# Causal attention with zeroed masked scores plus a gated token-mixing branch

A Trainium2 kernel in raw Bass, and a series of changes to it. Each change is traced through the code, then its result is given.

A token stage normalises and projects the tokens, and stores the high and low fp32r parts of q and k, the padded values and a gated branch in DRAM. The attention stage then walks eight groups of four heads. `q_op` and `k_op` hold two groups in two halves, which the sync engine refills. For each group the tensor engine writes score tiles into the three banks of `ps_s`, the scalar engine takes their exponentials into `probs`, GpSimd masks the diagonal blocks, and the tensor engine sums the weighted values in `ps_o`. Score pieces in `ps_m`, reduced by the vector engine into `part_max`, give `row_max` ahead of use; masked keys count with score 0, so the maximum has a floor of 0 except for the last query. Hand-counted semaphores, several of them with an initial credit, order everything.

## The inputs

The reference program's inputs, by name, type and shape:

~~~text
L0_attn_x: float32 [2, 2048, 256]
L0_attn_w_in: float32 [768, 256]
L0_attn_w_out: float32 [256, 256]
L0_ffn_W_r: float32 [256, 256]
L0_ffn_W_k: float32 [256, 256]
L0_ffn_W_v: float32 [256, 256]
L0_ffn_mu_r: float32 [256]
L0_ffn_mu_k: float32 [256]
~~~

## The kernel

This version passes the check below. Parts that the changes do not touch are left out, as marked.

~~~python
from contextlib import ExitStack
import concourse.bass as bass
from concourse import mybir
F32 = mybir.dt.float32
BF16 = mybir.dt.bfloat16
F32R = mybir.dt.float32r
ALU = mybir.AluOpType
ACT = mybir.ActivationFunctionType
AX_X = mybir.AxisListType.X
P = 128
B, T, C = 2, 2048, 256
H, HD = 16, 16
SCALE = 0.25
EPS = 1e-5
CC = C // P
CH = 512
NCH = T // CH
SUB = CH // P
NT = T // P
GH = 4
NG = H // GH
HW = 32
NEG = -1e30
LOWEST = -3e38
Q_PARTS = (0, 1, 0)
K_PARTS = (0, 0, 1)
ROWS = HD * len(Q_PARTS)
SHIFT_PARTS = 2
KROWS = ROWS + SHIFT_PARTS
HALF = 64
HEAD_AT = (0, 2, 1, 3)
PIECE0 = [SUB * (GH // 2) * u * (u + 1) // 2 for u in range(NCH + 1)]
PIECES = PIECE0[NCH]
AHEAD_FROM = 17
HALVES = 2
TOKEN_STEPS = 12
PIECES_FROM = TOKEN_STEPS + 8
PIECES_UNTIL = B * NCH * TOKEN_STEPS - 2
WEIGHT_AT = {(3, 3): 0, (3, 10): 1, (1, 2): 2, (2, 8): 3}
SV_AT = {(3, 2): 0, (3, 4): 1, (3, 7): 2, (3, 9): 3}
FIRST_SV_AT = {(0, 0): 0, (0, 1): 1, (0, 2): 2, (0, 3): 3}
MAX_STEPS = 4
NORM_STEPS = 4
LAG = 2
NORM_AT = GH * LAG + 1
KT0 = [SUB * u * (u + 1) // 2 for u in range(NCH + 1)]
KTILES = KT0[NCH]
SLOTS = KTILES * GH
OUT_AT = {**{(2, 8 + k): k for k in range(4)}, **{(3, k): 4 + k for k in range(16)}}
OUTS = B * NT
DIAGS = 8
OUT_CHUNKS = len(OUT_AT) // SUB
ORING = 4
PRING = 16
SRING = 3
MRING = 2
MBANKS = 2 * MRING
def piece(f):
    u = max(v for v in range(NCH) if PIECE0[v] <= f)
    js, pc = divmod(f - PIECE0[u], u + 1)
    j, s = divmod(js, SUB)
    return u, j, s, pc, (CH if pc < u else P * (s + 1))
def key_tiles(u):
    return SUB * (u + 1)
def first_query(u, kt):
    return P * max(0, kt - SUB * u)
def spread_pieces():
    halves = [(u, kt, half) for u in range(NCH) for kt in range(key_tiles(u)) for half in range(HALVES)]
    return {halves[(AHEAD_FROM * HALVES + f) % PIECES]: [f] for f in range(PIECES)}
SPREAD = spread_pieces()
HEAD_START = sum(len(SPREAD[u, kt, half]) for u, kt, half in SPREAD if KT0[u] + kt >= AHEAD_FROM)
def pieces_at(u, kt, half):
    return SPREAD[u, kt, half], KT0[u] + kt >= AHEAD_FROM
def score_uses(first, last):
    uses = []
    for u in range(NCH):
        for kt in range(key_tiles(u)):
            uses += [("scores", (KT0[u] + kt) * GH + at) for at in range(GH // 2)]
            if first and (u, kt) in FIRST_SV_AT:
                uses.append(("own suffix", FIRST_SV_AT[u, kt]))
            if (u, kt) in SV_AT and not last:
                uses.append(("suffix", SV_AT[u, kt]))
            uses += [("scores", (KT0[u] + kt) * GH + at) for at in range(GH // 2, GH)]
    return uses
def bank_of(what, which, G):
    first, last = G == 0, G == B * NG - 1
    before = sum(len(score_uses(g == 0, False)) for g in range(G))
    return (before + score_uses(first, last).index((what, which))) % SRING
def rows_of(h, rows):
    return slice(h // 2 * HALF, h // 2 * HALF + rows)
def pieces_beside_tokens(n, step):
    def until(at):
        return HEAD_START * min(max(0, at - PIECES_FROM), PIECES_UNTIL - PIECES_FROM) // (PIECES_UNTIL - PIECES_FROM)
    return range(until(n * TOKEN_STEPS + step), until(n * TOKEN_STEPS + step + 1))
def build(nc, x, w_in_t, w_r_t, w_k_t, w_v_t, w_out_t, mu_rk, out):
    parts_d = nc.dram_tensor("parts_d", [2, 2 * B, C, T], F32, kind="Internal").ap()
    vpad_d = nc.dram_tensor("vpad_d", [B * NG, P, NT, GH * HW], F32, kind="Internal").ap()
    ffn_d = nc.dram_tensor("ffn_d", [B * T, C], F32, kind="Internal").ap()
    with ExitStack() as whole:
        ident = whole.enter_context(nc.sbuf_tensor("ident", [P, P], F32))
        w_out_sb = whole.enter_context(nc.sbuf_tensor("w_out_sb", [P, CC, C], F32))
        consts_ready = whole.enter_context(nc.semaphore("consts_ready"))
# ... lines 103 to 107 left out
        with ExitStack() as ctx:
            attn_t = ctx.enter_context(nc.sbuf_tensor("attn_t", [P, B * CC, T], F32))
            stage_attention(nc, block, ops, stores, ident, attn_t, ffn_d, w_out_sb, out)
class Stores:
    CREDIT = 16
    PARTS = 2 * 2 * 16
    FREE = 2
    def __init__(self, nc, ctx):
        def sem(name):
            return ctx.enter_context(nc.semaphore(name))
        self.parts_stored = [sem("parts_stored0"), sem("parts_stored1")]
        self.v_stored = [sem("v_stored0"), sem("v_stored1")]
        self.ffn_stored = [sem("ffn_stored0"), sem("ffn_stored1")]
        self.gated_ready = sem("gated_ready")
    def parts_and_values(self, engine):
        for i in range(2):
            engine.wait_ge(self.parts_stored[i], self.CREDIT + NCH * self.PARTS)
            engine.wait_ge(self.v_stored[i], self.CREDIT + NCH * SUB * 16)
    def ffn(self, engine):
        for i in range(2):
            engine.wait_ge(self.ffn_stored[i], self.CREDIT + NCH * 16)
    def gates(self, engine):
        engine.wait_ge(self.gated_ready, self.FREE + B * NCH * 2)
class Operands:
    def __init__(self, nc, ctx, parts_d, vpad_d):
        def sb(name, shape, dt=F32):
            return ctx.enter_context(nc.sbuf_tensor(name, shape, dt))
        def sem(name):
            return ctx.enter_context(nc.semaphore(name))
        self.LOADS = len(Q_PARTS) * 2 * 16
        self.q_op = sb("q_op", [P, 2, GH // 2, T], F32R)
        self.k_op = sb("k_op", [P, 2, GH // 2, T], F32R)
        self.v_sb = sb("v_sb", [P, 2, NT, GH * HW])
        self.after = sb("after", [P, NT, GH, HD])
        self.v_after = sb("v_after", [P, 2, NT, GH * HW])
        self.keys_after = sb("keys_after", [P, P])
        self.ones = sb("ones", [P, P])
        self.mask = sb("mask", [P, P])
        self.part_max = sb("part_max", [P, NCH, GH * SUB, NCH + 1])
        self.floor = sb("floor", [P, 2])
        self.row_max = sb("row_max", [P, NCH, GH, SUB])
        self.shift = sb("shift", [P, NCH, SUB, SHIFT_PARTS, GH])
        self.shift_t = sb("shift_t", [P, 2, HW])
        self.consts_set, self.consts_made = sem("consts_set"), sem("consts_made")
        self.q_loaded = [sem("q_loaded0"), sem("q_loaded1")]
        self.k_loaded = [sem("k_loaded0"), sem("k_loaded1")]
        self.v_loaded = [sem("v_loaded0"), sem("v_loaded1")]
        self.piece_ready, self.piece_reduced = sem("piece_ready"), sem("piece_reduced")
        self.max_ready = sem("max_ready")
        self.hi_ready, self.shift_ready = sem("shift_hi_ready"), sem("shift_ready")
        self.after_ready = sem("after_ready")
        self.ones_placed = sem("ones_placed")
        self.chunk_loaded = [sem(f"chunk_loaded{c}") for c in range(NCH)]
# ... lines 161 to 163 left out
        self.shift_d = nc.dram_tensor("shift_d", [2, SHIFT_PARTS, 2, GH // 2, CH], F32, kind="Internal").ap()
        self.parts_in = parts_d.rearrange("r (z b) (cc g e j d) t -> r z (b cc) g e d j t", b=B, cc=CC, g=2, e=2, j=GH // 2)
        self.v_in = vpad_d.rearrange("(i g) p t f -> i g p t f", g=2)
    def set_constants(self, pool):
        pool.memset(self.ones[:], 1.0).then_inc(self.consts_set, 1)
        pool.memset(self.mask[:], 0.0).then_inc(self.consts_set, 1)
        pool.memset(self.floor[:], 0.0).then_inc(self.consts_set, 1)
        pool.memset(self.part_max[:], 0.0).then_inc(self.consts_set, 1)
        pool.memset(self.after[:, NT - 1], 0.0).then_inc(self.consts_set, 1)
        pool.wait_ge(self.consts_set, 5)
        pool.affine_select(out=self.keys_after[:], in_=self.ones[:], compare_op=ALU.is_gt, fill=0.0, base=0,
                           pattern=[[-1, P]], channel_multiplier=1).then_inc(self.consts_made, 1)
        pool.affine_select(out=self.mask[:], in_=self.mask[:], compare_op=ALU.is_ge, fill=NEG, base=0,
                           pattern=[[-1, P]], channel_multiplier=1).then_inc(self.consts_made, 1)
        pool.wait_ge(self.consts_made, 2)
        pool.affine_select(out=self.floor[:], in_=self.floor[:], compare_op=ALU.not_equal, fill=LOWEST,
                           base=-(P - 1), pattern=[[0, 2]], channel_multiplier=1).then_inc(self.consts_made, 1)
        for half in range(2):
            counts = self.v_after[:, half].rearrange("p t (h w) -> p t h w", w=HW)[:, :, :, HD:HW]
            pool.iota(counts, pattern=[[-P, NT], [0, GH], [0, HW - HD]], base=T - 1, channel_multiplier=-1,
                      allow_small_or_imprecise_dtypes=True).then_inc(self.consts_made, 1)
    def place_ones(self, sp):
        sp.wait_ge(self.consts_set, 5)
        for e in range(2):
            rows = self.k_op[e * HALF + ROWS:e * HALF + KROWS].rearrange("r p j (n w) -> r (p j n) w", w=P).bitcast(F32)
            sp.dma_start(rows, self.ones[0:SHIFT_PARTS].unsqueeze(1).broadcast_to([SHIFT_PARTS, GH * NT, P])).then_inc(self.ones_placed, 16)
    def load_scores(self, sp, i, p):
        for r in range(len(Q_PARTS)):
            for e in range(2):
                rows = slice(e * HALF + r * HD, e * HALF + (r + 1) * HD)
                sp.dma_start(self.q_op[rows, p].bitcast(F32),
                             self.parts_in[Q_PARTS[r], 0, i, p, e]).then_inc(self.q_loaded[p], 16)
                sp.dma_start(self.k_op[rows, p].bitcast(F32),
                             self.parts_in[K_PARTS[r], 1, i, p, e]).then_inc(self.k_loaded[p], 16)
    def load_chunk(self, sp, c):
        cols = slice(c * CH, (c + 1) * CH)
        for r in range(len(Q_PARTS)):
            for e in range(2):
                rows = slice(e * HALF + r * HD, e * HALF + (r + 1) * HD)
                sp.dma_start(self.q_op[rows, 0, :, cols].bitcast(F32),
                             self.parts_in[Q_PARTS[r], 0, 0, 0, e][:, :, cols]).then_inc(self.chunk_loaded[c], 16)
                sp.dma_start(self.k_op[rows, 0, :, cols].bitcast(F32),
                             self.parts_in[K_PARTS[r], 1, 0, 0, e][:, :, cols]).then_inc(self.chunk_loaded[c], 16)
    def loaded(self, p, groups):
        return (groups - (p == 0)) * self.LOADS
    def place_shift(self, sp, p, u, n):
        sp.wait_ge(self.shift_t_ready, n + 1)
        sp.wait_ge(self.shift_loaded[u % 2], (n // 2 + 1) * self.SHIFTS)
        by_block = self.shift_d[u % 2].rearrange("r e j (s b w) -> b s (r e j) w", s=SUB, w=HW)
        for b in range(P // HW):
            sp.dma_start(by_block[b], self.shift_t[b * HW:(b + 1) * HW, u % 2]).then_inc(self.shift_stored, 16)
        sp.wait_ge(self.shift_stored, (n + 1) * (P // HW) * 16)
        for part in range(SHIFT_PARTS):
            for e in range(2):
                row = e * HALF + ROWS + part
                sp.dma_start(self.q_op[row:row + 1, p, :, u * CH:(u + 1) * CH].bitcast(F32),
                             self.shift_d[u % 2, part, e].unsqueeze(0)).then_inc(self.shift_loaded[u % 2], 16)
    def load_values(self, sp, i, p):
        sp.dma_start(self.v_sb[:, p], self.v_in[i, p]).then_inc(self.v_loaded[p], 16)
    def add_up_after(self, pool, p, n, loads):
        pool.wait_ge(self.v_loaded[p], 16 * loads)
        values = self.v_sb[:, p].rearrange("p t (h w) -> p t h w", w=HW)
        for j in range(NT - 2, -1, -1):
            if j < NT - 2:
                pool.wait_ge(self.after_ready, n * (NT - 1) + NT - 2 - j)
            pool.tensor_tensor(self.after[:, j], self.after[:, j + 1], values[:, j + 1, :, 0:HD], ALU.add).then_inc(self.after_ready, 1)
    def score_piece(self, pe, ps_m, ring, f, p, base):
        u, j, s, pc, width = piece(f)
        pe.wait_ge(self.piece_reduced, base + f + 1 + MRING - ring)
        q0 = u * CH + s * P
        for e in (1, 0):
            rows = slice(e * HALF, e * HALF + ROWS)
            last = pe.matmul(ps_m[:, f % ring * 2 + e, 0:width], self.q_op[rows, p, j, q0:q0 + P],
                             self.k_op[rows, p, j, pc * CH:pc * CH + width], start=True, stop=True)
        last.then_inc(self.piece_ready, 1)
    def reduce_piece(self, dve, ps_m, ring, f, base):
        u, j, s, pc, width = piece(f)
        dve.wait_ge(self.piece_ready, base + f + 1)
        bank = f % ring * 2
        by_pair = self.part_max[:, u].rearrange("p (e j s) c -> p e j s c", j=GH // 2, s=SUB)[:, :, j, s]
        if pc < u:
            dve.tensor_reduce(by_pair[:, :, pc], ps_m[:, bank:bank + 2, 0:width], AX_X, ALU.max).then_inc(self.piece_reduced, 1)
            return
        if s > 0:
            dve.tensor_reduce(by_pair[:, :, pc], ps_m[:, bank:bank + 2, 0:s * P], AX_X, ALU.max)
        for e in range(2):
            block = ps_m[:, bank + e, s * P:width]
            floor = self.floor[:, 0:1] if u == NCH - 1 and s == SUB - 1 else 0.0
            last = dve.tensor_tensor_reduce(block, block, self.mask[:], 1.0, floor, ALU.add, ALU.max, by_pair[:, e, pc + 1:pc + 2])
        last.then_inc(self.piece_reduced, 1)
    def max_step(self, dve, k, u, n, reduced):
        by_head = [self.shift[:, u, :, part].rearrange("p s h -> p h s") for part in range(SHIFT_PARTS)]
        if k == 0:
            dve.wait_ge(self.piece_reduced, reduced + MRING)
            dve.tensor_reduce(self.row_max[:, u].rearrange("p h s -> p (h s)"), self.part_max[:, u, :, 0:u + 2], AX_X,
                              ALU.max).then_inc(self.max_ready, 1)
        if k == 1:
            dve.wait_ge(self.max_ready, n + 1)
            dve.tensor_scalar(by_head[0].bitcast(F32R), self.row_max[:, u], -1.0, None, ALU.mult).then_inc(self.hi_ready, 1)
        if k == 2:
            dve.wait_ge(self.hi_ready, n + 1)
            dve.scalar_tensor_tensor(by_head[1], self.row_max[:, u], -1.0, by_head[0], ALU.mult,
                                     ALU.subtract).then_inc(self.shift_ready, 1)
        if k == 3:
            dve.wait_ge(self.shift_ready, n + 1)
            if n >= 2:
                dve.wait_ge(self.shift_stored, (n - 1) * (P // HW) * 16)
            dve.transpose(self.shift_t[:, u % 2], self.shift[:, u].rearrange("p s r h -> p (s r h)")).then_inc(self.shift_t_ready, 1)
    def after_piece(self, dve, f, n0, base, close):
        for u in range(NCH):
            k = f + 1 - PIECE0[u + 1]
# ... lines 275 to 279 left out
def stage_tokens(nc, block, x, w_in_t, w_r_t, w_k_t, w_v_t, w_out_t, mu_rk,
                 parts_d, vpad_d, ffn_d, ident, w_out_sb, consts_ready, ops, stores):
    with ExitStack() as ctx:
        def sb(name, shape, dt=F32):
            return ctx.enter_context(nc.sbuf_tensor(name, shape, dt))
        def ps(name, shape):
            return ctx.enter_context(nc.psum_tensor(name, shape, F32))
        def sem(name):
            return ctx.enter_context(nc.semaphore(name))
# ... lines 289 to 331 left out
        CREDIT, PARTS_STORED, FREE = stores.CREDIT, stores.PARTS, stores.FREE
        @block.sync
        def _(sp):
            def load_chunk(c):
                sp.wait_ge(parts_stored[c % 2], CREDIT + (c // 2 + 1) * PARTS_STORED)
                ops.load_chunk(sp, c)
# ... lines 338 to 389 left out
        def _(pool):
            def batch(b, last):
                for c in range(NCH):
# ... lines 393 to 398 left out
                    for half in range(2):
                        tiles = slice(half * 2, half * 2 + 2)
                        pool.wait_ge(gated_ready, FREE + n * 2 + half + 1)
                        pool.tensor_tensor(ffn[:, par, tiles], ffn[:, par, tiles], x_in[:, par, tiles],
                                           ALU.add).then_inc(ffn_ready, 1)
            pool.memset(ident[:], 0.0).then_inc(setup_done, 1)
            pool.memset(zeros[:], 0.0).then_inc(setup_done, 1)
            pool.wait_ge(setup_done, 2)
            pool.affine_select(out=ident[:], in_=ident[:], compare_op=ALU.not_equal, fill=1.0, base=0,
                               pattern=[[-1, P]], channel_multiplier=1).then_inc(consts_ready, 1)
            pool.memset(v_pad[:, :, :, :, HD:HW], 1.0).then_inc(setup_done, 1)
            ops.set_constants(pool)
            for b in range(B):
                batch(b, b == B - 1)
        def token_stats(dve, n, par, loads):
# ... lines 414 to 420 left out
            dve.wait_ge(aggr_ready, n * SUB + SUB)
            dve.tensor_scalar(var_eps[:], mean_var[:, :, 1], EPS, None, ALU.add).then_inc(var_ready, 1)
        def normalise_tokens(dve, n, par):
            dve.wait_ge(root_ready, n + 1)
# ... lines 425 to 429 left out
            dve.wait_ge(newton, n * 4 + 3)
            dve.tensor_scalar(fix[:], fix[:], -0.5, 1.5, ALU.mult, ALU.add).then_inc(newton, 1)
            dve.wait_ge(newton, n * 4 + 4)
            dve.tensor_tensor(rstd[:], inv_root[:], fix[:], ALU.mult).then_inc(rstd_ready, 1)
# ... lines 434 to 438 left out
        def _(dve):
            def prev_terms(z):
                for cc in range(CC):
                    dve.tensor_scalar(mixed[:, z, cc], xn_t[:, cc, 0:CH], one_less_mu[:, z, cc:cc + 1],
                                      None, ALU.mult).then_inc(prev_ready, 1)
            def mix_tokens(n, z):
                for cc in range(CC):
                    dve.wait_ge(prev_ready, n * 4 + 2 * (1 - z) + cc + 1)
                    dve.scalar_tensor_tensor(mixed[:, z, cc], xn_t[:, cc, 1:CH + 1], mu[:, z, cc:cc + 1],
                                             mixed[:, z, cc], ALU.mult, ALU.add).then_inc(mixed_ready, 1)
            def low_part(n, par, j):
                dve.wait_ge(hi_ready, n * 4 + j + 1)
                dve.scalar_tensor_tensor(parts[:, par, 1, j], ps_qk[:, j % 2], SCALE if j < CC else 1.0,
                                         parts[:, par, 0, j], ALU.mult, ALU.subtract).then_inc(parts_ready, 1)
            def gate_half(n, par, half):
                dve.wait_ge(o_ready, n * 2 + half + 1)
                dve.wait_ge(gate_ready, FREE + n * 2 + half + 1)
                dve.tensor_tensor(ffn[:, par, half * 2:half * 2 + 2], ffn[:, par, half * 2:half * 2 + 2],
                                  ps_qk[:, half].rearrange("p (s c) -> p s c", c=C), ALU.mult).then_inc(gated_ready, 1)
            def batch(b, last):
                def pieces(c, step):
                    for f in pieces_beside_tokens(b * NCH + c, step):
                        ops.reduce_piece(dve, ps_m, 1, f, 0)
                        ops.after_piece(dve, f, 0, 0, False)
# ... lines 463 to 494 left out
            dve.wait_ge(mu_loaded, 16)
            dve.tensor_scalar(one_less_mu[:], mu[:], -1.0, 1.0, ALU.mult, ALU.add).then_inc(mu_ready, 1)
            dve.wait_ge(mu_ready, 1)
            for b in range(B):
                batch(b, b == B - 1)
        @block.scalar
        def _(act):
            def take_root(n):
                act.wait_ge(var_ready, n + 1)
                act.activation(root[:], var_eps[:], ACT.Sqrt).then_inc(root_ready, 1)
            def keep_tokens(n, first):
                act.wait_ge(xt_ready, n + 1)
                act.copy(xn_t[:, :, 0:1], zeros[:] if first else xn_t[:, :, CH:CH + 1]).then_inc(halo_ready, 1)
                act.wait_ge(halo_ready, n + 1)
                act.copy(xn_t[:, :, 1:CH + 1], ps_xt[:]).then_inc(xn_t_ready, 1)
            def high_part(n, par, j):
                act.wait_ge(qk_ready, n * 4 + j + 1)
                act.activation(parts[:, par, 0, j].bitcast(F32R), ps_qk[:, j % 2], ACT.Copy,
                               scale=SCALE if j < CC else 1.0).then_inc(hi_ready, 1)
            def keep_v(n, par, half):
                act.wait_ge(v_ready, n * 2 + half + 1)
                act.copy(v_pad[:, par, 2 * half:2 * half + 2, :, 0:HD],
                         ps_vr[:, half].rearrange("p s (h d) -> p s h d", d=HD)).then_inc(v_pad_ready, 1)
# ... lines 518 to 546 left out
        def _(pe):
# ... lines 548 to 564 left out
            def two_tiles(psum, half, lhs, weights):
                for s in range(2):
                    for cc in range(CC):
                        t = half * 2 + s
                        last = pe.matmul(psum[:, s], lhs[:, cc, t * P:(t + 1) * P], weights[:, cc],
                                         start=(cc == 0), stop=(cc == CC - 1))
                return last
            def batch(b, last_batch):
                def pieces(c, step):
                    at = (b * NCH + c, step)
                    some = pieces_beside_tokens(*at)
                    for f in some:
                        if f == 0:
                            pe.wait_ge(ops.consts_made, 3)
                        if f in PIECE0:
                            pe.wait_ge(ops.chunk_loaded[PIECE0.index(f)], 2 * ops.LOADS)
                        ops.score_piece(pe, ps_m, 1, f, 0, 0)
                for c in range(NCH):
                    n = b * NCH + c
# ... lines 584 to 621 left out
def stage_attention(nc, block, ops, stores, ident, attn_t, ffn_d, w_out_sb, out):
    with ExitStack() as ctx:
        def sb(name, shape, dt=F32):
            return ctx.enter_context(nc.sbuf_tensor(name, shape, dt))
        def ps(name, shape):
            return ctx.enter_context(nc.psum_tensor(name, shape, F32))
        def sem(name):
            return ctx.enter_context(nc.semaphore(name))
# ... lines 630 to 653 left out
        STORES = GH * 16
        USED = PRING // GH
        q_op, k_op, v_sb, after, v_after = ops.q_op, ops.k_op, ops.v_sb, ops.after, ops.v_after
        keys_after, ones, row_max, shift_loaded, SHIFTS = ops.keys_after, ops.ones, ops.row_max, ops.shift_loaded, ops.SHIFTS
        q_loaded, k_loaded, after_ready, max_ready, shift_ready = (
            ops.q_loaded, ops.k_loaded, ops.after_ready, ops.max_ready, ops.shift_ready)
        total = [buf[:, 0, half * 8:half * 8 + 8].rearrange("p (s a) f -> p s (a f)", s=SUB)
                 for buf in (v_sb, v_after) for half in range(ORING // 2)]
        def unit_of(i, p, u):
            return (i * 2 + p) * NCH + u
        def weighed_to(n):
            return n // NCH * KTILES + KT0[n % NCH] + USED
        @block.sync
        def _(sp):
            def keep_normed(i, p, u):
                sp.wait_ge(normed_ready, unit_of(i, p, u) + 3)
                for h in range(GH):
                    row = (p * GH + h) * HD
                    sp.dma_start(attn_t[row:row + HD, i, u * CH:(u + 1) * CH],
                                 normed[h * HW:h * HW + HD, u % 2]).then_inc(normed_stored[u % 2], 16)
            def store_chunk(n):
                sp.wait_ge(total_ready, SUB * (n + 1))
                sp.dma_start(out_tiles[n], total[n % ORING]).then_inc(out_stored[n % ORING], 16)
            def group(i, p, first=False, last=False):
                if not first:
                    keep_normed(i - 1 + p, 1 - p, NCH - 1)
                ops.place_shift(sp, p, 2, unit_of(i, p, 2))
                if not last:
                    if not first:
                        sp.wait_ge(scores_ready, (i * 2 + p) * SLOTS)
                    ops.load_scores(sp, i + p, 1 - p)
                    sp.wait_ge(masked_done, unit_of(i, p, 0) + 1)
                    sp.wait_ge(probs_used, weighed_to(unit_of(i, p, 0)))
                    ops.load_values(sp, i + p, 1 - p)
                keep_normed(i, p, 0)
                keep_normed(i, p, 1)
                ops.place_shift(sp, p, 3, unit_of(i, p, 3))
                if last:
                    store_chunk(0)
                keep_normed(i, p, 2)
                if not last:
                    ops.place_shift(sp, 1 - p, 0, unit_of(i, p, NCH))
                    ops.place_shift(sp, 1 - p, 1, unit_of(i, p, NCH + 1))
                if last:
                    for n in range(1, OUT_CHUNKS):
                        store_chunk(n)
                    keep_normed(i, p, NCH - 1)
                    for n in range(OUT_CHUNKS, B * NCH):
                        store_chunk(n)
# ... lines 703 to 715 left out
            for s in normed_stored:
                sp.wait_ge(s, STORES * (1 + B * NG * NCH // 2))
            for s in out_stored:
                sp.wait_ge(s, 16 * (B * NCH // ORING))
        @block.gpsimd
        def _(pool):
# ... lines 722 to 730 left out
            def load_chunk(n):
                if n >= ORING:
                    pool.wait_ge(out_stored[n % ORING], 16 * (n // ORING))
                pool.dma_start(total[n % ORING], ffn_tiles[n]).then_inc(ffn_loaded[n % ORING], 16)
            def group(i, p, first=False, last=False):
                G = i * 2 + p
                for u in range(NCH):
                    if u == 2 and not last:
                        pool.wait_ge(v_after_ready, G * 4 + 4)
                        ops.add_up_after(pool, 1 - p, G + 1, i + 1 + p)
                    if last and u == 1:
                        pool.wait_ge(masked_done, unit_of(i, p, 0) + 1)
                        pool.wait_ge(probs_used, weighed_to(unit_of(i, p, 0)))
                        for n in range(ORING):
                            load_chunk(n)
                    if last and u == NCH - 1:
                        for n in range(ORING, B * NCH - 1):
                            load_chunk(n)
                    if u == NCH - 1 and not last:
                        spread_weight(0, unit_of(i, p, NCH))
                    for kt in range(SUB * u, SUB * u + SUB):
                        for h in range(GH):
                            slot = (KT0[u] + kt) * GH + h
                            pool.wait_ge(probs_ready, G * SLOTS + slot + 1 + SRING)
                            pool.sem_inc(passed, 1)
                            blk = probs[:, slot % PRING, 0:P]
                            pool.affine_select(out=blk, in_=blk, compare_op=ALU.is_ge, fill=0.0, base=0,
                                               pattern=[[1, P]], channel_multiplier=-1).then_inc(probs_masked, 1)
                    if last and u == NCH - 1:
                        load_chunk(B * NCH - 1)
                    if u < NCH - 1:
                        spread_weight(u + 1, unit_of(i, p, u + 1))
# ... lines 763 to 771 left out
        def _(act):
            def weight(n, u):
                act.wait_ge(max_ready, n + 1)
                act.activation(masked_weight[:, u], row_max[:, u].rearrange("p h s -> p (h s)"), ACT.Exp,
                               scale=-1.0).then_inc(weight_ready, 1)
            def keep_suffix(p, quad, n, bank):
                act.wait_ge(suffix_ready, n + 1)
                act.copy(v_after[:, p, quad * SUB:(quad + 1) * SUB].rearrange("p s (h w) -> p (s h) w", w=HW)[:, :, 0:HD],
                         ps_s[:, bank, 0:SUB * GH * HD].rearrange("p (f d) -> p f d", d=HD)).then_inc(v_after_ready, 1)
            def keep_sums(n, par):
                act.wait_ge(masked_done, n + 2)
                act.wait_ge(probs_used, weighed_to(n + 1))
                act.wait_ge(normed_ready, n + 1)
                act.copy(sums[:, par], ps_o[:]).then_inc(sums_ready, 1)
            def group(i, p, first=False, last=False):
                G = i * 2 + p
                for u in range(NCH):
                    nxt = NCH if u == NCH - 1 else 0
                    for kt in range(key_tiles(u)):
                        width = CH - first_query(u, kt)
                        act.wait_ge(probs_used, G * KTILES + KT0[u] + kt + 1)
                        for h in range(GH):
                            slot = (KT0[u] + kt) * GH + h
                            act.wait_ge(scores_ready, G * SLOTS + slot + 1)
                            act.activation(probs[:, slot % PRING, 0:width],
                                           ps_s[:, bank_of("scores", slot, i * 2 + p), 0:width], ACT.Exp).then_inc(probs_ready, 1)
                            if h != GH // 2 - 1:
                                continue
                            if first and (u, kt) in FIRST_SV_AT:
                                keep_suffix(0, FIRST_SV_AT[u, kt], FIRST_SV_AT[u, kt],
                                            bank_of("own suffix", FIRST_SV_AT[u, kt], i * 2 + p))
                            if (u, kt) in SV_AT and not last:
                                keep_suffix(1 - p, SV_AT[u, kt], (G + 1) * 4 + SV_AT[u, kt],
                                            bank_of("suffix", SV_AT[u, kt], i * 2 + p))
                            if (u, kt) in WEIGHT_AT and not (nxt and last):
                                weight(unit_of(i, p, WEIGHT_AT[u, kt] + nxt), WEIGHT_AT[u, kt])
                        if kt == LAG - 1 and not (first and u == 0):
                            keep_sums(unit_of(i, p, u - 1), (u - 1) % 2)
                if last:
                    keep_sums(unit_of(i, p, NCH - 1), 1)
# ... lines 812 to 820 left out
        def _(dve):
# ... lines 822 to 840 left out
            def add_tile(k):
                n, t = divmod(k, SUB)
                dve.wait_ge(ffn_loaded[n % ORING], 16 * (n // ORING + 1))
                dve.wait_ge(y_ready, k + 1)
                dve.tensor_tensor(total[n % ORING][:, t], total[n % ORING][:, t], ps_m[:, k % MBANKS, 0:C],
                                  ALU.add).then_inc(total_ready, 1)
            def group(i, p, first=False, last=False):
                G = i * 2 + p
                for u in range(NCH):
                    for hs in range(key_tiles(u) * GH):
                        some, ahead = pieces_at(u, hs // GH, hs % GH // 2)
                        if hs % 2 == 0 and not (ahead and last):
                            base = (G + ahead) * PIECES
                            for f in some:
                                ops.reduce_piece(dve, ps_m, MRING, f, base)
                                ops.after_piece(dve, f, unit_of(i, p, NCH * ahead), base, f + 1 == PIECES)
                        for back, since in ((1, hs), (2, hs + key_tiles(u - 1) * GH)):
                            k, between = divmod(since - NORM_AT, GH)
                            if 0 <= k < NORM_STEPS and not between and u - back >= -1 and not (first and u < back):
                                norm_step(k, unit_of(i, p, u - back), (u - back) % 2, unit_of(i, p, u - back) // 2)
                        if last and hs % GH == GH - 1 and (u, hs // GH) in OUT_AT:
                            add_tile(OUT_AT[u, hs // GH])
                if last:
                    for k in range(NORM_STEPS):
                        norm_step(k, unit_of(i, p, NCH - 1), 1, G * (NCH // 2) + (NCH - 1) // 2)
                    for k in range(len(OUT_AT), OUTS):
                        add_tile(k)
# ... lines 868 to 873 left out
        def _(pe):
            def wait_for_bank(what, which, i, p, first, last):
                uses = score_uses(first, last)
                G = i * 2 + p
                at = uses.index((what, which)) - SRING
                if at < 0:
                    if not first:
                        pe.wait_ge(probs_ready, G * SLOTS + at + 1 + SRING)
                elif uses[at][0] == "scores":
                    pe.wait_ge(probs_ready, G * SLOTS + uses[at][1] + 1 + SRING)
                elif uses[at][0] == "own suffix":
                    pe.wait_ge(v_after_ready, uses[at][1] + 1)
                else:
                    pe.wait_ge(v_after_ready, (G + 1) * 4 + uses[at][1] + 1)
            def sum_suffix(p, quad, n, bank):
                pe.wait_ge(after_ready, (n + 1) * (NT - 1))
                tiles = slice(quad * SUB, (quad + 1) * SUB)
                values = v_sb[:, p, tiles].rearrange("p s (h w) -> p (s h) w", w=HW)[:, :, 0:HD]
                width = SUB * GH * HD
                pe.matmul(ps_s[:, bank, 0:width], keys_after[:], values, start=True, stop=False)
                pe.matmul(ps_s[:, bank, 0:width], ones[:], after[:, tiles].rearrange("p s h d -> p (s h d)"),
                          start=False, stop=True).then_inc(suffix_ready, 1)
            def score_tile(u, kt, at, i, p, first, last):
                slot = (KT0[u] + kt) * GH + at
                h = HEAD_AT[at]
                rows = rows_of(h, KROWS)
                q0 = first_query(u, kt)
                wait_for_bank("scores", slot, i, p, first, last)
                pe.matmul(ps_s[:, bank_of("scores", slot, i * 2 + p), 0:CH - q0], k_op[rows, p, h % 2, kt * P:(kt + 1) * P],
                          q_op[rows, p, h % 2, u * CH + q0:(u + 1) * CH], start=True, stop=True).then_inc(scores_ready, 1)
            def weigh_values(p, u, kt, G):
                n = G * NCH + u
                if kt == 0:
                    pe.wait_ge(sums_ready, n + 1)
                if kt < SUB * u:
                    pe.wait_ge(probs_ready, G * SLOTS + (KT0[u] + kt + 1) * GH + SRING)
                else:
                    pe.wait_ge(probs_masked, n * (SUB * GH) + (kt - SUB * u + 1) * GH)
                q0 = first_query(u, kt)
                for at, h in enumerate(HEAD_AT):
                    last = pe.matmul(ps_o[h * HW:(h + 1) * HW, q0:CH], v_sb[:, p, kt, h * HW:(h + 1) * HW],
                                     probs[:, ((KT0[u] + kt) * GH + at) % PRING, 0:CH - q0],
                                     start=(kt == 0), stop=(kt == key_tiles(u) - 1))
                last.then_inc(probs_used, 1)
# ... lines 918 to 926 left out
            def finish_unit(p, u, G, step):
                weigh_values(p, u, key_tiles(u) - LAG + step, G)
            def output_tile(k):
                n, t = divmod(k, SUB)
                b, c = divmod(n, NCH)
                if k < MBANKS:
                    pe.wait_ge(ops.piece_reduced, B * NG * PIECES + MRING)
                else:
                    pe.wait_ge(total_ready, k + 1 - MBANKS)
                pe.wait_ge(normed_stored[c % 2], ((b + 1) * NG * (NCH // 2) - (NCH // 2 - 1 - c // 2) + 1) * STORES)
                for cc in range(CC):
                    last = pe.matmul(ps_m[:, k % MBANKS, 0:C], attn_t[:, b * CC + cc, c * CH + t * P:c * CH + (t + 1) * P],
                                     w_out_sb[:, cc], start=(cc == 0), stop=(cc == CC - 1))
                last.then_inc(y_ready, 1)
            def between_scores(i, p, u, kt, first, last):
                G = i * 2 + p
                nxt = NCH if u == NCH - 1 else 0
                if kt == LAG - 1 and u > 0:
                    masked_keys(p, u - 1, G)
                elif kt == LAG - 1 and not first:
                    masked_keys(1 - p, NCH - 1, G - 1)
                if last and (u, kt) in OUT_AT:
                    output_tile(OUT_AT[u, kt])
                if first and (u, kt) in FIRST_SV_AT:
                    wait_for_bank("own suffix", FIRST_SV_AT[u, kt], i, p, first, last)
                    sum_suffix(0, FIRST_SV_AT[u, kt], 0, bank_of("own suffix", FIRST_SV_AT[u, kt], i * 2 + p))
                if (u, kt) in SV_AT and not last:
                    wait_for_bank("suffix", SV_AT[u, kt], i, p, first, last)
                    sum_suffix(1 - p, SV_AT[u, kt], G + 1, bank_of("suffix", SV_AT[u, kt], i * 2 + p))
            def group(i, p, first=False, last=False):
                G = i * 2 + p
                if not first:
                    pe.wait_ge(q_loaded[p], ops.loaded(p, i + 1))
                    pe.wait_ge(k_loaded[p], ops.loaded(p, i + 1))
                for u in range(NCH):
                    nxt = NCH if u == NCH - 1 else 0
                    pe.wait_ge(shift_loaded[u % 2], (G * (NCH // 2) + u // 2 + 2) * SHIFTS)
                    for kt in range(key_tiles(u)):
                        for at in range(GH):
                            score_tile(u, kt, at, i, p, first, last)
                            some, ahead = pieces_at(u, kt, at // 2)
                            if at % 2 == 0 and not (ahead and last):
                                for f in some:
                                    if ahead and f == 0:
                                        pe.wait_ge(q_loaded[1 - p], ops.loaded(1 - p, i + 1 + p))
                                        pe.wait_ge(k_loaded[1 - p], ops.loaded(1 - p, i + 1 + p))
                                    ops.score_piece(pe, ps_m, MRING, f, 1 - p if ahead else p, (G + ahead) * PIECES)
                            if at == GH // 2 - 1:
                                between_scores(i, p, u, kt, first, last)
                            if at == GH - 1:
                                if kt >= LAG:
                                    weigh_values(p, u, kt - LAG, G)
                                elif u > 0:
                                    finish_unit(p, u - 1, G, kt)
                                elif not first:
                                    finish_unit(1 - p, NCH - 1, G - 1, kt)
                if last:
                    masked_keys(p, NCH - 1, G)
                    for step in range(LAG):
                        finish_unit(p, NCH - 1, G, step)
                    for k in range(len(OUT_AT), OUTS):
                        output_tile(k)
            pe.wait_ge(ops.ones_placed, 2 * 16)
            for c in range(NCH):
                pe.wait_ge(ops.chunk_loaded[c], 2 * ops.LOADS)
            pe.wait_ge(ops.piece_reduced, HEAD_START + MRING)
            stores.gates(pe)
            group(0, 0, first=True)
# ... lines 995 to 998 left out
def kernel(L0_attn_x, L0_attn_w_in, L0_attn_w_out, L0_ffn_W_r, L0_ffn_W_k, L0_ffn_W_v, L0_ffn_mu_r, L0_ffn_mu_k):
    import numpy as np
    import concourse.bacc as bacc
    from concourse.bass_utils import run_bass_kernel_spmd
    def laid(a, turn=False):
        a = np.asarray(a)
        return np.ascontiguousarray(a.T if turn else a)
# ... lines 1006 to 1016 left out
    args = [nc.dram_tensor(name, a.shape, F32, kind="ExternalInput").ap() for name, a in inputs.items()]
    y = nc.dram_tensor("y", (B * T, C), F32, kind="ExternalOutput").ap()
# ... lines 1019 to 1022 left out
~~~

## The check

Each version is built for the chip and then run in the instruction-level simulator with its race detector on. The run must end, and the outputs must be finite and agree with the reference within bounds. A version can fail by a data race (a PSUM bank conflict among them), a semaphore race, a deadlock, NaN or inf, wrong values, a read of memory that it has not written, or a refusal by the build. The simulator fills memory that was never written with NaN and refuses most reads of bytes that still belong to an earlier tile.

## Change 1, to the kernel above

This one passes the check and is taken as given; some later changes start from it.

~~~diff
--- before.py
+++ after.py
@@ -142,9 +142,9 @@
         self.v_after = sb("v_after", [P, 2, NT, GH * HW])
         self.keys_after = sb("keys_after", [P, P])
         self.ones = sb("ones", [P, P])
-        self.mask = sb("mask", [P, P])
+        self.mask16 = sb("mask16", [P, 2, P], BF16)
+        self.pick16 = sb("pick16", [P, 2, P], BF16)
         self.part_max = sb("part_max", [P, NCH, GH * SUB, NCH + 1])
-        self.floor = sb("floor", [P, 2])
         self.row_max = sb("row_max", [P, NCH, GH, SUB])
         self.shift = sb("shift", [P, NCH, SUB, SHIFT_PARTS, GH])
         self.shift_t = sb("shift_t", [P, 2, HW])
@@ -166,18 +166,27 @@
         self.v_in = vpad_d.rearrange("(i g) p t f -> i g p t f", g=2)
     def set_constants(self, pool):
         pool.memset(self.ones[:], 1.0).then_inc(self.consts_set, 1)
-        pool.memset(self.mask[:], 0.0).then_inc(self.consts_set, 1)
-        pool.memset(self.floor[:], 0.0).then_inc(self.consts_set, 1)
+        pool.memset(self.mask16[:], 0.0).then_inc(self.consts_set, 1)
+        pool.memset(self.pick16[:], 0.0).then_inc(self.consts_set, 1)
         pool.memset(self.part_max[:], 0.0).then_inc(self.consts_set, 1)
         pool.memset(self.after[:, NT - 1], 0.0).then_inc(self.consts_set, 1)
         pool.wait_ge(self.consts_set, 5)
         pool.affine_select(out=self.keys_after[:], in_=self.ones[:], compare_op=ALU.is_gt, fill=0.0, base=0,
                            pattern=[[-1, P]], channel_multiplier=1).then_inc(self.consts_made, 1)
-        pool.affine_select(out=self.mask[:], in_=self.mask[:], compare_op=ALU.is_ge, fill=NEG, base=0,
-                           pattern=[[-1, P]], channel_multiplier=1).then_inc(self.consts_made, 1)
-        pool.wait_ge(self.consts_made, 2)
-        pool.affine_select(out=self.floor[:], in_=self.floor[:], compare_op=ALU.not_equal, fill=LOWEST,
-                           base=-(P - 1), pattern=[[0, 2]], channel_multiplier=1).then_inc(self.consts_made, 1)
+        for e in range(2):
+            rows = slice(e * HALF, (e + 1) * HALF)
+            for half in range(2):
+                pool.wait_ge(self.consts_made, 1 + 4 * e + 2 * half)
+                mask, pick = self.mask16[rows, half], self.pick16[rows, half]
+                pool.affine_select(out=mask, in_=mask, compare_op=ALU.is_ge, fill=NEG, base=half * HALF,
+                                   pattern=[[-1, P]], channel_multiplier=1).then_inc(self.consts_made, 1)
+                pool.wait_ge(self.consts_made, 2 + 4 * e + 2 * half)
+                pool.affine_select(out=pick, in_=pick, compare_op=ALU.not_equal, fill=1.0, base=half * HALF,
+                                   pattern=[[-1, P]], channel_multiplier=1).then_inc(self.consts_made, 1)
+        pool.wait_ge(self.consts_made, 9)
+        floor = self.part_max[:, NCH - 1].rearrange("p (h s) c -> p h s c", s=SUB)[:, :, SUB - 1, NCH]
+        pool.affine_select(out=floor, in_=floor, compare_op=ALU.not_equal, fill=LOWEST,
+                           base=-(P - 1), pattern=[[0, GH]], channel_multiplier=1).then_inc(self.consts_made, 1)
         for half in range(2):
             counts = self.v_after[:, half].rearrange("p t (h w) -> p t h w", w=HW)[:, :, :, HD:HW]
             pool.iota(counts, pattern=[[-P, NT], [0, GH], [0, HW - HD]], base=T - 1, channel_multiplier=-1,
@@ -234,23 +243,20 @@
         for e in (1, 0):
             rows = slice(e * HALF, e * HALF + ROWS)
             last = pe.matmul(ps_m[:, f % ring * 2 + e, 0:width], self.q_op[rows, p, j, q0:q0 + P],
-                             self.k_op[rows, p, j, pc * CH:pc * CH + width], start=True, stop=True)
+                             self.k_op[rows, p, j, pc * CH:pc * CH + width], start=True, stop=(pc < u))
+        if pc == u:
+            for k in range(2):
+                for e in (1, 0):
+                    half = slice(e * HALF, (e + 1) * HALF)
+                    last = pe.matmul(ps_m[:, f % ring * 2 + e, s * P + k * HALF:width], self.pick16[half, k],
+                                     self.mask16[half, k, k * HALF:P], start=False, stop=(k == 1))
         last.then_inc(self.piece_ready, 1)
     def reduce_piece(self, dve, ps_m, ring, f, base):
         u, j, s, pc, width = piece(f)
         dve.wait_ge(self.piece_ready, base + f + 1)
         bank = f % ring * 2
-        by_pair = self.part_max[:, u].rearrange("p (e j s) c -> p e j s c", j=GH // 2, s=SUB)[:, :, j, s]
-        if pc < u:
-            dve.tensor_reduce(by_pair[:, :, pc], ps_m[:, bank:bank + 2, 0:width], AX_X, ALU.max).then_inc(self.piece_reduced, 1)
-            return
-        if s > 0:
-            dve.tensor_reduce(by_pair[:, :, pc], ps_m[:, bank:bank + 2, 0:s * P], AX_X, ALU.max)
-        for e in range(2):
-            block = ps_m[:, bank + e, s * P:width]
-            floor = self.floor[:, 0:1] if u == NCH - 1 and s == SUB - 1 else 0.0
-            last = dve.tensor_tensor_reduce(block, block, self.mask[:], 1.0, floor, ALU.add, ALU.max, by_pair[:, e, pc + 1:pc + 2])
-        last.then_inc(self.piece_reduced, 1)
+        both = self.part_max[:, u].rearrange("p (e j s) c -> p e j s c", j=GH // 2, s=SUB)[:, :, j, s, pc]
+        dve.tensor_reduce(both, ps_m[:, bank:bank + 2, 0:width], AX_X, ALU.max).then_inc(self.piece_reduced, 1)
     def max_step(self, dve, k, u, n, reduced):
         by_head = [self.shift[:, u, :, part].rearrange("p s h -> p h s") for part in range(SHIFT_PARTS)]
         if k == 0:
~~~

## Change 2, on top of change 1

~~~diff
--- before.py
+++ after.py
@@ -243,13 +243,7 @@
         for e in (1, 0):
             rows = slice(e * HALF, e * HALF + ROWS)
             last = pe.matmul(ps_m[:, f % ring * 2 + e, 0:width], self.q_op[rows, p, j, q0:q0 + P],
-                             self.k_op[rows, p, j, pc * CH:pc * CH + width], start=True, stop=(pc < u))
-        if pc == u:
-            for k in range(2):
-                for e in (1, 0):
-                    half = slice(e * HALF, (e + 1) * HALF)
-                    last = pe.matmul(ps_m[:, f % ring * 2 + e, s * P + k * HALF:width], self.pick16[half, k],
-                                     self.mask16[half, k, k * HALF:P], start=False, stop=(k == 1))
+                             self.k_op[rows, p, j, pc * CH:pc * CH + width], start=True, stop=True)
         last.then_inc(self.piece_ready, 1)
     def reduce_piece(self, dve, ps_m, ring, f, base):
         u, j, s, pc, width = piece(f)
@@ -581,7 +575,7 @@
                     some = pieces_beside_tokens(*at)
                     for f in some:
                         if f == 0:
-                            pe.wait_ge(ops.consts_made, 3)
+                            pe.wait_ge(ops.consts_made, 10)
                         if f in PIECE0:
                             pe.wait_ge(ops.chunk_loaded[PIECE0.index(f)], 2 * ops.LOADS)
                         ops.score_piece(pe, ps_m, 1, f, 0, 0)
@@ -681,13 +675,14 @@
                 sp.wait_ge(total_ready, SUB * (n + 1))
                 sp.dma_start(out_tiles[n], total[n % ORING]).then_inc(out_stored[n % ORING], 16)
             def group(i, p, first=False, last=False):
+                if not last:
+                    if not first:
+                        sp.wait_ge(scores_ready, (i * 2 + p) * SLOTS)
+                    ops.load_scores(sp, i + p, 1 - p)
                 if not first:
                     keep_normed(i - 1 + p, 1 - p, NCH - 1)
                 ops.place_shift(sp, p, 2, unit_of(i, p, 2))
                 if not last:
-                    if not first:
-                        sp.wait_ge(scores_ready, (i * 2 + p) * SLOTS)
-                    ops.load_scores(sp, i + p, 1 - p)
                     sp.wait_ge(masked_done, unit_of(i, p, 0) + 1)
                     sp.wait_ge(probs_used, weighed_to(unit_of(i, p, 0)))
                     ops.load_values(sp, i + p, 1 - p)
~~~

The change drops the `pick16`/`mask16` matmuls from `score_piece`, raises the tensor engine's `consts_made` wait to 10, and moves `load_scores` to the start of `group`. Two things are to be checked: whether the output stays within bounds when `row_max` also covers later keys of the diagonal block, and whether `scores_ready` orders the moved load after every read of the `q_op` and `k_op` half it overwrites.

`max_step` takes the maximum over `part_max` columns `0:u + 2`: one column per piece, and column `u + 1`, which no piece writes and which holds the floor. A diagonal piece now contributes all `P * (s + 1)` columns that its `start=True` matmul wrote, up to 127 later keys included. The same `row_max` enters every weight of a query: `by_head[0]` and `by_head[1]` add its negative to the scores, and `weight` takes `ACT.Exp` of it with `scale=-1.0` for masked keys. Values and the ones of `v_pad` are weighted alike in `ps_o`, so a larger `row_max` scales numerators and denominators by one factor, which cancels. Allowed exponents stay at or below 0, and all of a query's fp32 weights would underflow only if a later key's score exceeded the allowed maximum by more than about 87, which tokens normalised before the projection make unlikely.

Group G's load overwrites half `1 - p`. Group G − 1 reads that half with 160 score matmuls and with its own pieces 46 to 79, at key tiles 0 to 16; its later pieces read half `p`. Matmuls complete in program order, so `scores_ready` at G × 160 covers all these reads. Those scores need no copy that the sync engine issues after it enters group G, so the earlier wait closes no circle. In group 0, half 1 has no earlier reader, because the token stage's `score_piece` passes p = 0.

Verdict: it passes the check.

Result: the version passed the check.

## Change 3, on top of change 1

~~~diff
--- before.py
+++ after.py
@@ -149,8 +149,8 @@
         self.shift = sb("shift", [P, NCH, SUB, SHIFT_PARTS, GH])
         self.shift_t = sb("shift_t", [P, 2, HW])
         self.consts_set, self.consts_made = sem("consts_set"), sem("consts_made")
-        self.q_loaded = [sem("q_loaded0"), sem("q_loaded1")]
-        self.k_loaded = [sem("k_loaded0"), sem("k_loaded1")]
+        self.front_loaded = [sem("front_loaded0"), sem("front_loaded1")]
+        self.back_loaded = [sem("back_loaded0"), sem("back_loaded1")]
         self.v_loaded = [sem("v_loaded0"), sem("v_loaded1")]
         self.piece_ready, self.piece_reduced = sem("piece_ready"), sem("piece_reduced")
         self.max_ready = sem("max_ready")
@@ -196,14 +196,16 @@
         for e in range(2):
             rows = self.k_op[e * HALF + ROWS:e * HALF + KROWS].rearrange("r p j (n w) -> r (p j n) w", w=P).bitcast(F32)
             sp.dma_start(rows, self.ones[0:SHIFT_PARTS].unsqueeze(1).broadcast_to([SHIFT_PARTS, GH * NT, P])).then_inc(self.ones_placed, 16)
-    def load_scores(self, sp, i, p):
+    def load_scores(self, sp, i, p, half):
+        cols = slice(half * (T // 2), (half + 1) * (T // 2))
+        loaded = (self.front_loaded, self.back_loaded)[half][p]
         for r in range(len(Q_PARTS)):
             for e in range(2):
                 rows = slice(e * HALF + r * HD, e * HALF + (r + 1) * HD)
-                sp.dma_start(self.q_op[rows, p].bitcast(F32),
-                             self.parts_in[Q_PARTS[r], 0, i, p, e]).then_inc(self.q_loaded[p], 16)
-                sp.dma_start(self.k_op[rows, p].bitcast(F32),
-                             self.parts_in[K_PARTS[r], 1, i, p, e]).then_inc(self.k_loaded[p], 16)
+                sp.dma_start(self.q_op[rows, p, :, cols].bitcast(F32),
+                             self.parts_in[Q_PARTS[r], 0, i, p, e][:, :, cols]).then_inc(loaded, 16)
+                sp.dma_start(self.k_op[rows, p, :, cols].bitcast(F32),
+                             self.parts_in[K_PARTS[r], 1, i, p, e][:, :, cols]).then_inc(loaded, 16)
     def load_chunk(self, sp, c):
         cols = slice(c * CH, (c + 1) * CH)
         for r in range(len(Q_PARTS)):
@@ -214,7 +216,7 @@
                 sp.dma_start(self.k_op[rows, 0, :, cols].bitcast(F32),
                              self.parts_in[K_PARTS[r], 1, 0, 0, e][:, :, cols]).then_inc(self.chunk_loaded[c], 16)
     def loaded(self, p, groups):
-        return (groups - (p == 0)) * self.LOADS
+        return (groups - (p == 0)) * 2 * self.LOADS
     def place_shift(self, sp, p, u, n):
         sp.wait_ge(self.shift_t_ready, n + 1)
         sp.wait_ge(self.shift_loaded[u % 2], (n // 2 + 1) * self.SHIFTS)
@@ -581,7 +583,7 @@
                     some = pieces_beside_tokens(*at)
                     for f in some:
                         if f == 0:
-                            pe.wait_ge(ops.consts_made, 3)
+                            pe.wait_ge(ops.consts_made, 10)
                         if f in PIECE0:
                             pe.wait_ge(ops.chunk_loaded[PIECE0.index(f)], 2 * ops.LOADS)
                         ops.score_piece(pe, ps_m, 1, f, 0, 0)
@@ -661,8 +663,8 @@
         USED = PRING // GH
         q_op, k_op, v_sb, after, v_after = ops.q_op, ops.k_op, ops.v_sb, ops.after, ops.v_after
         keys_after, ones, row_max, shift_loaded, SHIFTS = ops.keys_after, ops.ones, ops.row_max, ops.shift_loaded, ops.SHIFTS
-        q_loaded, k_loaded, after_ready, max_ready, shift_ready = (
-            ops.q_loaded, ops.k_loaded, ops.after_ready, ops.max_ready, ops.shift_ready)
+        front_loaded, back_loaded, after_ready, max_ready, shift_ready = (
+            ops.front_loaded, ops.back_loaded, ops.after_ready, ops.max_ready, ops.shift_ready)
         total = [buf[:, 0, half * 8:half * 8 + 8].rearrange("p (s a) f -> p s (a f)", s=SUB)
                  for buf in (v_sb, v_after) for half in range(ORING // 2)]
         def unit_of(i, p, u):
@@ -681,16 +683,18 @@
                 sp.wait_ge(total_ready, SUB * (n + 1))
                 sp.dma_start(out_tiles[n], total[n % ORING]).then_inc(out_stored[n % ORING], 16)
             def group(i, p, first=False, last=False):
+                if not last:
+                    if not first:
+                        sp.wait_ge(scores_ready, (i * 2 + p) * SLOTS)
+                    ops.load_scores(sp, i + p, 1 - p, 0)
                 if not first:
                     keep_normed(i - 1 + p, 1 - p, NCH - 1)
                 ops.place_shift(sp, p, 2, unit_of(i, p, 2))
                 if not last:
-                    if not first:
-                        sp.wait_ge(scores_ready, (i * 2 + p) * SLOTS)
-                    ops.load_scores(sp, i + p, 1 - p)
                     sp.wait_ge(masked_done, unit_of(i, p, 0) + 1)
                     sp.wait_ge(probs_used, weighed_to(unit_of(i, p, 0)))
                     ops.load_values(sp, i + p, 1 - p)
+                    ops.load_scores(sp, i + p, 1 - p, 1)
                 keep_normed(i, p, 0)
                 keep_normed(i, p, 1)
                 ops.place_shift(sp, p, 3, unit_of(i, p, 3))
@@ -962,8 +966,8 @@
             def group(i, p, first=False, last=False):
                 G = i * 2 + p
                 if not first:
-                    pe.wait_ge(q_loaded[p], ops.loaded(p, i + 1))
-                    pe.wait_ge(k_loaded[p], ops.loaded(p, i + 1))
+                    pe.wait_ge(front_loaded[p], ops.loaded(p, i + 1))
+                    pe.wait_ge(back_loaded[p], ops.loaded(p, i + 1))
                 for u in range(NCH):
                     nxt = NCH if u == NCH - 1 else 0
                     pe.wait_ge(shift_loaded[u % 2], (G * (NCH // 2) + u // 2 + 2) * SHIFTS)
@@ -974,8 +978,9 @@
                             if at % 2 == 0 and not (ahead and last):
                                 for f in some:
                                     if ahead and f == 0:
-                                        pe.wait_ge(q_loaded[1 - p], ops.loaded(1 - p, i + 1 + p))
-                                        pe.wait_ge(k_loaded[1 - p], ops.loaded(1 - p, i + 1 + p))
+                                        pe.wait_ge(front_loaded[1 - p], ops.loaded(1 - p, i + 1 + p))
+                                    if ahead and f == PIECE0[NCH // 2]:
+                                        pe.wait_ge(back_loaded[1 - p], ops.loaded(1 - p, i + 1 + p))
                                     ops.score_piece(pe, ps_m, MRING, f, 1 - p if ahead else p, (G + ahead) * PIECES)
                             if at == GH // 2 - 1:
                                 between_scores(i, p, u, kt, first, last)
~~~

The change splits `load_scores` into column halves counted by `front_loaded` and `back_loaded`, issues the front half earlier, and raises a `consts_made` wait to 10. Two things are to be checked: whether every piece reading columns from `T // 2` on follows a wait on `back_loaded`, and whether the sync engine can reach each half's load without awaiting work that itself awaits that load.

`T // 2` is 1024, or two chunks of 512. Pieces with u of 0 or 1 are f = 0 to 23 and read query and key columns below 1024. `PIECE0[NCH // 2]` is 24, the first piece with u = 2. Ahead pieces run in order from 0 to 45, so the `back_loaded` wait at f = 24 precedes all that touch the back half. Pieces 46 to 79 and the score tiles follow the two waits at the group's start; group 0 uses `chunk_loaded` instead. A call makes 12 copies of 16, or 192, which is the `2 * self.LOADS` that `loaded` counts.

In its group the front load waits at most for `scores_ready` at G × 160, scores of earlier groups, which follow every earlier read of that half. The back load also follows `keep_normed` for group G − 1's last unit, whose norm steps the vector engine ends at key tile 5 of group G, `place_shift` for u = 2, whose pieces end at f = 47 in key tile 0, and the `masked_done` and `probs_used` waits. Those ask for group G − 1's masked keys and weighing, which the tensor engine finishes issuing at key tiles 0 and 1 of group G. It first awaits these loads at tile 17, by `front_loaded`, and at tile 29, by `back_loaded`, so no circle closes.

Verdict: it passes the check.

Result: the version passed the check.

## Change 4, on top of change 1

~~~diff
--- before.py
+++ after.py
@@ -82,10 +82,8 @@
                 uses.append(("suffix", SV_AT[u, kt]))
             uses += [("scores", (KT0[u] + kt) * GH + at) for at in range(GH // 2, GH)]
     return uses
-def bank_of(what, which, G):
-    first, last = G == 0, G == B * NG - 1
-    before = sum(len(score_uses(g == 0, False)) for g in range(G))
-    return (before + score_uses(first, last).index((what, which))) % SRING
+def bank_of(what, which, first, last):
+    return (score_uses(first, last).index((what, which)) + 2 * first) % SRING
 def rows_of(h, rows):
     return slice(h // 2 * HALF, h // 2 * HALF + rows)
 def pieces_beside_tokens(n, step):
@@ -581,7 +579,7 @@
                     some = pieces_beside_tokens(*at)
                     for f in some:
                         if f == 0:
-                            pe.wait_ge(ops.consts_made, 3)
+                            pe.wait_ge(ops.consts_made, 10)
                         if f in PIECE0:
                             pe.wait_ge(ops.chunk_loaded[PIECE0.index(f)], 2 * ops.LOADS)
                         ops.score_piece(pe, ps_m, 1, f, 0, 0)
@@ -681,13 +679,14 @@
                 sp.wait_ge(total_ready, SUB * (n + 1))
                 sp.dma_start(out_tiles[n], total[n % ORING]).then_inc(out_stored[n % ORING], 16)
             def group(i, p, first=False, last=False):
+                if not last:
+                    if not first:
+                        sp.wait_ge(scores_ready, (i * 2 + p) * SLOTS)
+                    ops.load_scores(sp, i + p, 1 - p)
                 if not first:
                     keep_normed(i - 1 + p, 1 - p, NCH - 1)
                 ops.place_shift(sp, p, 2, unit_of(i, p, 2))
                 if not last:
-                    if not first:
-                        sp.wait_ge(scores_ready, (i * 2 + p) * SLOTS)
-                    ops.load_scores(sp, i + p, 1 - p)
                     sp.wait_ge(masked_done, unit_of(i, p, 0) + 1)
                     sp.wait_ge(probs_used, weighed_to(unit_of(i, p, 0)))
                     ops.load_values(sp, i + p, 1 - p)
@@ -800,15 +799,15 @@
                             slot = (KT0[u] + kt) * GH + h
                             act.wait_ge(scores_ready, G * SLOTS + slot + 1)
                             act.activation(probs[:, slot % PRING, 0:width],
-                                           ps_s[:, bank_of("scores", slot, i * 2 + p), 0:width], ACT.Exp).then_inc(probs_ready, 1)
+                                           ps_s[:, bank_of("scores", slot, first, last), 0:width], ACT.Exp).then_inc(probs_ready, 1)
                             if h != GH // 2 - 1:
                                 continue
                             if first and (u, kt) in FIRST_SV_AT:
                                 keep_suffix(0, FIRST_SV_AT[u, kt], FIRST_SV_AT[u, kt],
-                                            bank_of("own suffix", FIRST_SV_AT[u, kt], i * 2 + p))
+                                            bank_of("own suffix", FIRST_SV_AT[u, kt], first, last))
                             if (u, kt) in SV_AT and not last:
                                 keep_suffix(1 - p, SV_AT[u, kt], (G + 1) * 4 + SV_AT[u, kt],
-                                            bank_of("suffix", SV_AT[u, kt], i * 2 + p))
+                                            bank_of("suffix", SV_AT[u, kt], first, last))
                             if (u, kt) in WEIGHT_AT and not (nxt and last):
                                 weight(unit_of(i, p, WEIGHT_AT[u, kt] + nxt), WEIGHT_AT[u, kt])
                         if kt == LAG - 1 and not (first and u == 0):
@@ -905,7 +904,7 @@
                 rows = rows_of(h, KROWS)
                 q0 = first_query(u, kt)
                 wait_for_bank("scores", slot, i, p, first, last)
-                pe.matmul(ps_s[:, bank_of("scores", slot, i * 2 + p), 0:CH - q0], k_op[rows, p, h % 2, kt * P:(kt + 1) * P],
+                pe.matmul(ps_s[:, bank_of("scores", slot, first, last), 0:CH - q0], k_op[rows, p, h % 2, kt * P:(kt + 1) * P],
                           q_op[rows, p, h % 2, u * CH + q0:(u + 1) * CH], start=True, stop=True).then_inc(scores_ready, 1)
             def weigh_values(p, u, kt, G):
                 n = G * NCH + u
@@ -955,10 +954,10 @@
                     output_tile(OUT_AT[u, kt])
                 if first and (u, kt) in FIRST_SV_AT:
                     wait_for_bank("own suffix", FIRST_SV_AT[u, kt], i, p, first, last)
-                    sum_suffix(0, FIRST_SV_AT[u, kt], 0, bank_of("own suffix", FIRST_SV_AT[u, kt], i * 2 + p))
+                    sum_suffix(0, FIRST_SV_AT[u, kt], 0, bank_of("own suffix", FIRST_SV_AT[u, kt], first, last))
                 if (u, kt) in SV_AT and not last:
                     wait_for_bank("suffix", SV_AT[u, kt], i, p, first, last)
-                    sum_suffix(1 - p, SV_AT[u, kt], G + 1, bank_of("suffix", SV_AT[u, kt], i * 2 + p))
+                    sum_suffix(1 - p, SV_AT[u, kt], G + 1, bank_of("suffix", SV_AT[u, kt], first, last))
             def group(i, p, first=False, last=False):
                 G = i * 2 + p
                 if not first:
~~~

The change computes `bank_of` from `first` and `last` instead of a running count over groups, moves `load_scores` earlier, and raises a `consts_made` wait to 10. Two things are to be checked: whether `wait_for_bank` at a group's start awaits the last reader of the `ps_s` bank to be written, and whether the moved load follows every read of the `q_op` and `k_op` half it overwrites.

`score_uses(True, False)` lists 160 scores, 4 own suffixes and 4 suffixes, 168 uses. No suffix stands at (3, 15), so uses 165, 166 and 167 are slots 157, 158 and 159. With `+ 2 * first` they take banks 2, 0 and 1. Group 1 has `first` false, so its use 0 takes bank 0, last read by slot 158's `ACT.Exp`.

For that use `wait_for_bank` has `at` = −3 and awaits `probs_ready` ≥ 160 − 3 + 1 + 3 = 161. `SRING` = 3 of this is credit, so 158 activations have finished: slots 0 to 157. The waits on `q_loaded`, `k_loaded` and `shift_loaded` count copies, not slot 158's read. The matmul can write bank 0 while the scalar engine reads it. The Trainium skill, "PSUM — Partial Sum Buffer", says that two engines on one bank and quadrant at once collide and that colliding reads return wrong data.

The moved load holds. It overwrites half `1 - p`, and `scores_ready` at G × 160 follows group G − 1's pieces and scores on that half, since matmuls complete in program order. The bank hand-over alone breaks the version.

Verdict: it fails with a data race.

Result: the version failed with a data race.

~~~text
PsumBankConflict: PSUM bank conflict (core 0): PE WRITE(ps_s) and the earlier Activation READ(ps_s) both use PSUM bank 0, partitions 0-31, and nothing orders them: the earlier instruction is Activation instruction #272 and engine PE is only synchronized with Activation instructions through #271. Two engines may not access one 2048-byte PSUM bank within the same 32-partition quadrant at the same time, reads included and whether or not their bytes overlap (here partitions 0-127 on Activation and 0-127 on PE): the bank is one single-ported RAM per partition and the hardware does not arbitrate. On trn2 the NEFF runs to completion and NRT reports TRAINIUM_NC_ERROR_TYPE_PSUM_COLLISION (NRT_EXEC_COMPLETED_WITH_ERR, code 1004), a colliding read can return corrupted data and a colliding Activation or DVE write is mostly dropped; measured for every pairing of a PE write, an Activation read or write and a DVE read or write in one block, clean across quadrants and across banks. Order the two with a semaphore wait, or put them on different banks. (neuron-cc's scheduler fences such pairs, in a pass concourse does not run; Tile serializes the accesses to each PSUM bank.)
[cut]
~~~

## Change 5, to the kernel above

~~~diff
--- before.py
+++ after.py
@@ -183,7 +183,7 @@
             pool.iota(counts, pattern=[[-P, NT], [0, GH], [0, HW - HD]], base=T - 1, channel_multiplier=-1,
                       allow_small_or_imprecise_dtypes=True).then_inc(self.consts_made, 1)
     def place_ones(self, sp):
-        sp.wait_ge(self.consts_set, 5)
+        sp.wait_ge(self.consts_set, 4)
         for e in range(2):
             rows = self.k_op[e * HALF + ROWS:e * HALF + KROWS].rearrange("r p j (n w) -> r (p j n) w", w=P).bitcast(F32)
             sp.dma_start(rows, self.ones[0:SHIFT_PARTS].unsqueeze(1).broadcast_to([SHIFT_PARTS, GH * NT, P])).then_inc(self.ones_placed, 16)
~~~

The change lowers the `consts_set` count that `place_ones` awaits before its copies from 5 to 4. Two things are to be checked: whether a count of 4 guarantees that the memset of `ones` has finished before the copies read it, and whether no later sync-engine work relies on this wait for the memset that the fifth count stands for.

`set_constants` issues five memsets on GpSimd, each adding 1 to `consts_set`, in the order `ones`, `mask`, `floor`, `part_max`, `after`. The Trainium skill, "GPSIMD Engine Reference", says that each core starts an instruction only after finishing its share of the one before, and that an instruction completes when all eight cores have read and written. The memsets therefore complete in program order. A count of 4 means that `ones`, the only source of the two copies in `place_ones`, is written.

The fifth count stands for `self.after[:, NT - 1]`. In SBUF the printed sync-engine copies name `ones`, `q_op`, `k_op`, `shift_t`, `v_sb`, `normed`, `attn_t` and `total`, whose views lie in `v_sb` and `v_after`; none touches `after`. Its readers are `add_up_after` on GpSimd, which comes after `pool.wait_ge(self.consts_set, 5)` in GpSimd's own program, and `sum_suffix`, which waits for `after_ready` from those additions. Both keep their order against the fifth memset without the sync engine's wait, and `consts_made` still follows all five.

Verdict: it passes the check.

Result: the version passed the check.

## Change 6, on top of change 1

~~~diff
--- before.py
+++ after.py
@@ -581,7 +581,7 @@
                     some = pieces_beside_tokens(*at)
                     for f in some:
                         if f == 0:
-                            pe.wait_ge(ops.consts_made, 3)
+                            pe.wait_ge(ops.consts_made, 10)
                         if f in PIECE0:
                             pe.wait_ge(ops.chunk_loaded[PIECE0.index(f)], 2 * ops.LOADS)
                         ops.score_piece(pe, ps_m, 1, f, 0, 0)
@@ -681,13 +681,14 @@
                 sp.wait_ge(total_ready, SUB * (n + 1))
                 sp.dma_start(out_tiles[n], total[n % ORING]).then_inc(out_stored[n % ORING], 16)
             def group(i, p, first=False, last=False):
+                if not last:
+                    if not first:
+                        sp.wait_ge(scores_ready, (i * 2 + p) * SLOTS)
+                    ops.load_scores(sp, i + p, 1 - p)
                 if not first:
                     keep_normed(i - 1 + p, 1 - p, NCH - 1)
                 ops.place_shift(sp, p, 2, unit_of(i, p, 2))
                 if not last:
-                    if not first:
-                        sp.wait_ge(scores_ready, (i * 2 + p) * SLOTS)
-                    ops.load_scores(sp, i + p, 1 - p)
                     sp.wait_ge(masked_done, unit_of(i, p, 0) + 1)
                     sp.wait_ge(probs_used, weighed_to(unit_of(i, p, 0)))
                     ops.load_values(sp, i + p, 1 - p)
~~~

The change raises the tensor engine's `consts_made` wait from 3 to 10 and moves `load_scores`, with its `scores_ready` wait, to the start of the sync engine's `group`. Two things are to be checked: whether `consts_made` reaches 10 without depending on the waiting pieces, and whether `scores_ready` alone orders the moved load after every read of the `q_op` and `k_op` half it overwrites.

`set_constants` adds 1 to `consts_made` for `keys_after`, then 8 for the mask and pick selects. The waits before those selects run 1, 2, up to 8, each naming the count just made; after `pool.wait_ge(self.consts_made, 9)` the floor select makes 10, and two iotas follow. GpSimd reaches all this before its first `batch`, waiting only on `setup_done`, `consts_set` and `consts_made`, which its own instructions raise. So 10 is reached without any piece. It covers all four parts of `mask16` and `pick16`, and the floor in `part_max` reaches the vector engine through `piece_ready`.

Group G's load writes rows 0 to 47 of each 64-row block in half `1 - p`. The readers of that half in group G − 1 are its pieces 46 to 79, at key tiles 0 to 16, and 160 score matmuls; pieces from tile 17 on read half `p`. Matmuls complete in program order, so `scores_ready` ≥ G × 160 follows every read. Those scores need no copy that the sync engine issues after it enters group G, so the earlier wait closes no circle. In group 0 the load fills half 1, which no earlier piece reads: the token stage passes p = 0. The shift rows 48 and 49 lie outside the load.

Verdict: it passes the check.

Result: the version passed the check.
